# A change to a kernel

A Trainium2 kernel in raw Bass. Each change is traced through the code before it is run; then its result is given, and at the end why.

## The inputs

From the reference program:

~~~python
kernel_name = 'mk_xattn_ffn_d2_seqx_r2_98ad44'
~~~

The reference program's inputs, by name, type and shape:

~~~text
x: float32 [4, 1024, 512]
ctx_1024: float32 [4, 64, 512]
mask_BxS2_bf1: bool [4, 64]
L0_ffn_rhs: float32 [512, 512]
L1_xattn_Wq: float32 [512, 1024]
L1_xattn_Wk: float32 [512, 1024]
L1_xattn_Wv: float32 [512, 1024]
L1_xattn_Wo: float32 [1024, 512]
L1_xattn_inv_temp: float32 [16]
L1_ffn_router_w: float32 [2, 8, 512]
L1_ffn_router_b: float32 [2, 8]
L1_ffn_expert_w: float32 [2, 8, 512, 512]
L1_ffn_expert_b: float32 [2, 8, 512]
~~~

## The kernel

This version passes the check below. Parts that the changes do not touch are left out, as marked.

~~~python
import concourse.bass as bass
from concourse import mybir
from contextlib import ExitStack
P = 128
BATCH, SEQ, D = 4, 1024, 512
KV = 64
HEADS, DH = 16, 64
TOPK = 32
EXPERTS, LAYERS, CHOICES = 8, 2, 2
TOKENS = BATCH * SEQ
TILES = TOKENS // P
TPB = SEQ // P
DC = D // P
PAIRS = HEADS // 2
G = 2
GROUPS = TILES // G
GPB = GROUPS // BATCH
SLOTS = (CHOICES * TOKENS + EXPERTS * (P - 1)) // P
TOKEN_ZERO = TOKENS // 2
LN_EPS = 1e-5
NORM_EPS = 1e-8
# ... lines 22 to 24 left out
TAKEN = -3.4e38
# ... lines 26 to 35 left out
def wait_for(eng, sem, count):
    eng.wait_ge(sem, count)
    if not isinstance(count, int):
        eng.sem_inc(HELD["waited"], 1)
def free_slot(eng, released, t, depth, per=1):
    if not isinstance(t, int) or t >= depth:
        wait_for(eng, released, (t - depth + 1) * per)
def pipeline(eng, count, stages, slots=2):
    stages = [(stage[0], stage[1], stage[2] if len(stage) > 2 else count) for stage in stages]
    cuts = sorted({cut for lag, _, steps in stages for cut in (lag, min(lag + slots, lag + steps), lag + steps)})
    for a, b in zip(cuts, cuts[1:]):
        live = [(lag, stage) for lag, stage, steps in stages if lag <= a < lag + steps]
        def window(w, place):
            for lag, stage in live:
                stage(w - lag, (place - lag) % slots)
        looped = (b - a) // slots * slots if all(a - lag >= slots for lag, _ in live) else 0
        if looped >= 2 * slots:
            with eng.Fori(0, looped // slots) as body:
                for n in range(slots):
                    window(body * slots + (a + n), a + n)
            a += looped
        for w in range(a, b):
            window(w, w)
def build(nc, x, ctxT, ctx, mask, rhs, WqT, Wk, Wv, Wo, inv_temp, rwT, rb, ewT, eb, out):
    top = ExitStack()
    with top:
        def scope(recycle=False):
# ... lines 63 to 69 left out
            def sb(name, shape, dt=fp32):
                return stack.enter_context(nc.sbuf_tensor(name, shape, dt))
            def ps(name, shape, dt=fp32):
                return stack.enter_context(nc.psum_tensor(name, shape, dt))
            def sem(name):
                if not recycle:
                    return stack.enter_context(nc.semaphore(name))
                used.append(nc.alloc_semaphore(name))
                return used[-1]
            return stack, sb, ps, sem
        keep, sb, ps, sem = scope()
        top.enter_context(keep)
        X = sb("X", [P, TILES, D])
# ... lines 83 to 85 left out
        maskrow = sb("maskrow", [1, BATCH, HEADS // 2, KV], bf16)
# ... lines 87 to 89 left out
        made = nc.dram_tensor("made", (SLOTS * P, D), fp32, kind="Internal").ap()
        constants(nc, scope, ident, identb, mhalf, onesrow, maskrow, mask)
        attention, asb, _, _ = scope()
        with attention:
            KT = asb("KT", [P, PAIRS, BATCH * KV])
            VT = asb("VT", [P, PAIRS, BATCH * KV])
            wq = asb("wq", [P, DC, D], bf16)
            wscale = asb("wscale", [P, D])
            phase_a(nc, scope, X, x, ctxT, ctx, ident, mhalf, KT, VT, Wk, Wv, inv_temp, rhs, wq, wscale)
            phase_b(nc, scope, X, wq, wscale, identb, mhalf)
            phase_c(nc, scope, X, KT, VT, WqT, Wo, ident, mhalf, maskrow, onesrow)
        routing, rsb, _, _ = scope()
        with routing:
            R = Routing(rsb)
            W = rsb("expert_W", [P, EXPERTS, DC, D])
            for layer in range(LAYERS):
                route(nc, scope, R, layer, X, W, ident, mhalf, rwT, rb, ewT, hidden, made)
                experts(nc, scope, R, layer, W, ident, eb, hidden, made)
            combine(nc, scope, R, X, made, out)
def constants(nc, scope, ident, identb, mhalf, onesrow, maskrow, mask):
    stack, sb, ps, sem = scope()
    with stack:
        m8 = sb("m8", [1, BATCH, KV], u8)
# ... lines 113 to 117 left out
        def _(sp):
            sp.dma_start(m8[0:1, :, :], mask.rearrange("(o b) s -> o b s", o=1)).then_inc(mask_in, 16)
            sp.wait_ge(mask_in, 16)
# ... lines 121 to 131 left out
        def _(dve):
            dve.wait_ge(mask_in, 16)
            for n in range(HEADS // 2):
                dve.tensor_scalar(maskrow[0:1, :, n, :], m8[0:1, :, :], 1.0, -MASKED, ALU.subtract, ALU.mult)
def rstd_steps(pool, rstd, nmr, mv, mhalf, chain, base, done):
    pool.tensor_scalar(rstd, mv[:, :, 1], LN_EPS, None, ALU.add).then_inc(chain, 1)
    pool.tensor_scalar(nmr, mv[:, :, 0], -1.0, None, ALU.mult).then_inc(chain, 1)
# ... lines 139 to 141 left out
    pool.tensor_tensor(nmr, nmr, rstd, ALU.mult).then_inc(done, 1)
def phase_a(nc, scope, X, x, ctxT, ctx, ident, mhalf, KT, VT, Wk, Wv, inv_temp, rhs, wq, wscale):
    stack, sb, ps, sem = scope()
    with stack:
        DEEP = 4
        cT = sb("a_cT", [P, DC, BATCH * KV])
        cn = sb("a_cn", [KV, BATCH, D])
# ... lines 149 to 155 left out
        probs = sb("a_probs", [P, DEEP, G, KV])
        Z = sb("a_Z", [P, DEEP, G])
        rZ = sb("a_rZ", [P, DEEP, G])
        pT = sb("a_pT", [KV, DEEP, G, P])
        wk = sb("a_wk", [P, DC, HEADS * DH])
        wv = sb("a_wv", [P, DC, HEADS * DH])
        it = sb("a_it", [P, PAIRS])
# ... lines 163 to 173 left out
        c_in = sem("a_c_in")
        x_in = [sem(f"a_x_in{n}") for n in range(DEEP)]
# ... lines 176 to 193 left out
        it_in = sem("a_it_in")
        it_done = sem("a_it_done")
        k_mm = sem("a_k_mm")
        v_mm = sem("a_v_mm")
        k_out = sem("a_k_out")
        v_out = sem("a_v_out")
        w_chain = sem("a_w_chain")
        wabs_done = sem("a_wabs_done")
        wmax_done = sem("a_wmax_done")
        block = stack.enter_context(nc.Block())
        xv = x.rearrange("(t p) d -> p t d", p=P)
        S = psS[:, 0:G * KV].rearrange("p (g s) -> p g s", g=G)
# ... lines 206 to 214 stand in the diff
            pipeline(sp, GROUPS, [(0, load)], DEEP)
        AT = 3
        WT = 9
        @block.vector
        def _(dve):
            def stats(i, s):
                wait_for(dve, x_in[s], (i // DEEP + 1) * 16)
                free_slot(dve, rstd_done, i, DEEP)
                for g in range(G):
                    last = dve.bn_stats(bn[:, s, g, :], X[:, i * G + g, :])
                last.then_inc(bn_done, 1)
                wait_for(dve, bn_done, i + 1)
                for g in range(G):
                    last = dve.bn_aggr(mv[:, s, g, :], bn[:, s, g, :])
                last.then_inc(mv_done, 1)
            def row_max(i, s):
                wait_for(dve, s_mm, i + 1)
                free_slot(dve, p_done, i, DEEP)
                dve.tensor_reduce(nmax[:, s, :], S, AX.X, ALU.max, negate=True).then_inc(nmax_done, 1)
            def inverse(i, s):
                wait_for(dve, p_done, i + 1)
                free_slot(dve, x_done, i, DEEP)
                dve.reciprocal(rZ[:, s, :], Z[:, s, :]).then_inc(rZ_done, 1)
            def residual(i, s):
                wait_for(dve, o_mm, i + 1)
                wait_for(dve, rZ_done, i + 1)
                for g in range(G):
                    xt = X[:, i * G + g, :]
                    last = dve.scalar_tensor_tensor(xt, psO[:, g, :], rZ[:, s, g:g + 1], xt, ALU.mult, ALU.add)
                last.then_inc(x_done, 1)
            def copy_V(p, s):
                wait_for(dve, v_mm, p + 1)
                dve.tensor_copy(VT[:, bass.ds(p, 1), :].rearrange("p o n -> p (o n)"),
                                psV[:, 0:BATCH * KV]).then_inc(v_out, 1)
            def quantize_rhs(n, s):
                if n == 0:
                    dve.wait_ge(w_in, 16)
                    dve.tensor_reduce(wabs[:, :], w[:, :, :].rearrange("p k n -> p n k"), AX.X, ALU.max,
                                      apply_absolute_value=True).then_inc(wabs_done, 1)
                if n == 1:
                    dve.wait_ge(wmax_done, 1)
                    dve.tensor_scalar(wscale[:, :], wmax[:, :], 1e-12, 1.0 / INT8_MAX, ALU.max,
                                      ALU.mult).then_inc(w_chain, 1)
                    dve.wait_ge(w_chain, 1)
                    dve.reciprocal(winv[:, :], wscale[:, :]).then_inc(w_chain, 1)
                if n == 2:
                    dve.wait_ge(w_chain, 2)
                    for k in range(DC):
                        dve.tensor_tensor(w[:, k, :], w[:, k, :], winv[:, :], ALU.mult).then_inc(w_chain, 1)
# ... lines 264 to 273 left out
            dve.tensor_scalar(it8[:, :], it[:, :], DH ** -0.5, None, ALU.mult).then_inc(it_done, 1)
            pipeline(dve, GROUPS, [(4, row_max), (0, stats), (5, inverse), (6, residual), (AT, copy_V, PAIRS),
                                   (WT, quantize_rhs, 6)], DEEP)
        @block.gpsimd
        def _(pool):
            def rstds(i, s):
# ... lines 280 to 286 left out
            pipeline(pool, GROUPS, [(0, rstds), (WT, reduce_rhs, 1)], DEEP)
        @block.scalar
        def _(act):
            def norm(i, s):
                wait_for(act, rstd_done, i + 1)
                free_slot(act, yT_mm, i, 2)
                for g in range(G):
                    last = act.activation(y[:, s % 2, g, :], X[:, i * G + g, :], ACT.Identity,
                                          bias=nmr[:, s, g:g + 1], scale=rstd[:, s, g:g + 1])
                last.then_inc(y_done, 1)
            def copy_yT(i, s):
                wait_for(act, yT_mm, i + 1)
                free_slot(act, s_mm, i, 2)
                act.activation(yT[:, s % 2, :, :, :], psT[:, :, :, :], ACT.Copy).then_inc(yT_done, 1)
            def exps(i, s):
                wait_for(act, nmax_done, i + 1)
                free_slot(act, pT_mm, i, DEEP)
                free_slot(act, rZ_done, i, DEEP)
                for g in range(G):
                    last = act.activation(probs[:, s, g, :], S[:, g, :], ACT.Exp, bias=nmax[:, s, g:g + 1],
                                          accum_out=Z[:, s, g:g + 1])
                last.then_inc(p_done, 1)
            def copy_pT(i, s):
                wait_for(act, pT_mm, i + 1)
                free_slot(act, o_mm, i, DEEP)
                act.activation(pT[:, s, :, :], PT, ACT.Copy).then_inc(pT_done, 1)
            def copy_K(p, s):
                wait_for(act, k_mm, p + 1)
# ... lines 315 to 320 stand in the diff
            act.wait_ge(it_done, 1)
            pipeline(act, GROUPS, [(1, norm), (2, copy_yT), (4, exps), (5, copy_pT), (AT, copy_K, PAIRS)], DEEP)
        @block.tensor
        def _(pe):
            pe.wait_ge(c_in, 32)
            def transpose_y(i, s):
                wait_for(pe, y_done, i + 1)
                free_slot(pe, yT_done, i, 1)
                for g in range(G):
                    for k in range(DC):
                        mm = pe.transpose(psT[:, g, k, :], y[:, s % 2, g, k * P:(k + 1) * P], ident[:, :])
                mm.then_inc(yT_mm, 1)
            def scores(i, s):
                wait_for(pe, yT_done, i + 1)
                free_slot(pe, p_done, i, 1)
                for g in range(G):
                    for k in range(DC):
                        mm = pe.matmul(S[:, g, :], yT[:, s % 2, g, k, :],
                                       cT[:, k, bass.ds((i // GPB) * KV, KV)], start=(k == 0), stop=(k == DC - 1))
# ... lines 340 to 352 left out
            def keys_values(p, s):
                for weights, acc, loaded, done, released in ((wk, psK, wk_in, k_mm, k_out), (wv, psV, wv_in, v_mm, v_out)):
                    if isinstance(p, int) and p == 0:
                        pe.wait_ge(loaded, 16)
                    free_slot(pe, released, p, 1)
                    for k in range(DC):
                        mm = pe.matmul(acc[:, 0:BATCH * KV], weights[:, k, p * P:(p + 1) * P], cT[:, k, :],
                                       start=(k == 0), stop=(k == DC - 1))
                    mm.then_inc(done, 1)
            pipeline(pe, GROUPS, [(2, transpose_y), (5, transpose_p), (6, values), (3, scores), (AT, keys_values, PAIRS)],
                     DEEP)
def phase_b(nc, scope, X, wq, wscale, identb, mhalf):
    stack, sb, ps, sem = scope()
    with stack:
# ... lines 367 to 398 left out
        def _(dve):
            dve.memset(minus_round[:, :], -ROUND).then_inc(constant, 1)
            def stats(i, s):
                free_slot(dve, rstd_done, i, DEEP)
                for g in range(G):
                    last = dve.bn_stats(bn[:, s, g, :], X[:, i * G + g, :])
                last.then_inc(bn_done, 1)
                wait_for(dve, bn_done, i + 1)
                for g in range(G):
                    last = dve.bn_aggr(mv[:, s, g, :], bn[:, s, g, :])
                last.then_inc(mv_done, 1)
            def quantize(i, s):
                wait_for(dve, y_done, i + 1)
                dve.tensor_reduce(amax[:, s, :], y[:, s, :, :], AX.X, ALU.max,
                                  apply_absolute_value=True).then_inc(sc_chain, 1)
                wait_for(dve, sc_chain, i * 4 + 1)
                dve.tensor_scalar(scale[:, i % (2 * DEEP), :], amax[:, s, :], 1e-12, 1.0 / INT8_MAX, ALU.max,
                                  ALU.mult).then_inc(sc_chain, 1)
# ... lines 417 to 419 left out
                for g in range(G):
                    yt = y[:, s, g, :]
                    last = dve.tensor_scalar(yt, yt, inv[:, s, g:g + 1], INT8_MAX, ALU.mult, ALU.min)
                last.then_inc(sc_chain, 1)
# ... lines 424 to 426 left out
            def rescale(i, s):
                wait_for(dve, o_mm, i + 1)
                free_slot(dve, x_done, i, 2)
                for g in range(G):
                    last = dve.scalar_tensor_tensor(delta[:, s % 2, g, :], psO[:, s % 2, g, :],
                                                    scale[:, i % (2 * DEEP), g:g + 1], wscale[:, :], ALU.mult, ALU.mult)
                last.then_inc(d_done, 1)
            pipeline(dve, GROUPS, [(0, stats), (5, rescale), (2, quantize)], DEEP)
        @block.gpsimd
        def _(pool):
            def rstds(i, s):
# ... lines 438 to 441 left out
            def residual(i, s):
                wait_for(pool, d_done, i + 1)
                xt = X[:, bass.ds(i * G, G), :]
                pool.tensor_tensor(xt, delta[:, s % 2, :, :], xt, ALU.add).then_inc(x_done, 1)
            pipeline(pool, GROUPS, [(6, residual), (0, rstds)], DEEP)
        @block.scalar
        def _(act):
            def norm(i, s):
                wait_for(act, rstd_done, i + 1)
                free_slot(act, q_done, i, DEEP)
                for g in range(G):
                    last = act.activation(y[:, s, g, :], X[:, i * G + g, :], ACT.Identity,
                                          bias=nmr[:, s, g:g + 1], scale=rstd[:, s, g:g + 1])
                last.then_inc(y_done, 1)
# ... lines 456 to 460 left out
            def copy_qT(i, s):
                wait_for(act, qT_mm, i + 1)
                free_slot(act, o_mm, i, 2)
                act.activation(qT[:, s % 2, :, :, :], psT[:, s % 2, :, :, :], ACT.Copy).then_inc(qT_done, 1)
            act.wait_ge(constant, 1)
            pipeline(act, GROUPS, [(1, norm), (4, copy_qT), (3, unround)], DEEP)
        @block.tensor
        def _(pe):
# ... lines 469 to 483 left out
            pipeline(pe, GROUPS, [(4, transpose_q), (4, product)], DEEP)
def phase_c(nc, scope, X, KT, VT, WqT, Wo, ident, mhalf, maskrow, onesrow):
    stack, sb, ps, sem = scope()
    with stack:
        HK = KV // 2
        M = sb("c_M", [P, 2, DC, HEADS * KV])
# ... lines 490 to 493 left out
        wo = sb("c_wo", [P, 2, D])
        bn = sb("c_bn", [P, 2, 1, 6])
        mv = sb("c_mv", [P, 2, 1, 2])
        rstd = sb("c_rstd", [P, 2, 1])
        nmr = sb("c_nmr", [P, 2, 1])
        y = sb("c_y", [P, D])
        yT = sb("c_yT", [P, 2, DC, P])
        S = sb("c_S", [P, 2, HEADS, KV])
        nmax = sb("c_nmax", [P, HEADS])
        SN = sb("c_SN", [P, HEADS, HK])
        W = sb("c_W", [P, 2, HEADS, HK])
        top = sb("c_top", [P, 2, HEADS, HK // 2 + 1])
# ... lines 506 to 512 stand in the diff
        aT = sb("c_aT", [P, PAIRS, P])
        psY = ps("c_psY", [P, DC, P])
        psS = ps("c_psS", [P, HEADS, KV])
        psA = ps("c_psA", [P, PAIRS, P])
        psO = ps("c_psO", [P, D])
        psM = ps("c_psM", [P, DC, P])
        psU = ps("c_psU", [P, D])
        wq_in = [sem(f"c_wq_in{n}") for n in range(2)]
        wo_in = [sem(f"c_wo_in{n}") for n in range(2)]
        blocks_zero = sem("c_blocks_zero")
        kb_done = sem("c_kb_done")
        vb_done = sem("c_vb_done")
        m_mm = sem("c_m_mm")
        m_done = sem("c_m_done")
        u_mm = sem("c_u_mm")
        u_done = sem("c_u_done")
        bn_done = sem("c_bn_done")
        mv_done = sem("c_mv_done")
        chain = sem("c_chain")
        rstd_done = sem("c_rstd_done")
        y_done = sem("c_y_done")
        yT_mm = sem("c_yT_mm")
        yT_done = sem("c_yT_done")
        s_mm = sem("c_s_mm")
        s_done = sem("c_s_done")
# ... lines 538 to 543 stand in the diff
        rden_done = sem("c_rden_done")
        a_done = sem("c_a_done")
        aT_mm = sem("c_aT_mm")
        aT_done = sem("c_aT_done")
        o_mm = sem("c_o_mm")
        x_done = sem("c_x_done")
        block = stack.enter_context(nc.Block())
        HALF = HEADS // 2
        STEPS = 11
        PREPS = BATCH * PAIRS
        @block.sync
        def _(sp):
            def load_wq(u, s):
                free_slot(sp, m_mm, u, 2)
                sp.dma_start(wq[:, s, :], WqT[bass.ds((u % PAIRS) * P, P), :]).then_inc(wq_in[s], 16)
            def load_wo(u, s):
                free_slot(sp, u_mm, u, 2)
                sp.dma_start(wo[:, s, :], Wo[bass.ds((u % PAIRS) * P, P), :]).then_inc(wo_in[s], 16)
            pipeline(sp, PREPS, [(-8, load_wq), (-5, load_wo)])
        @block.vector
        def _(dve):
            def stats(t, s):
                free_slot(dve, rstd_done, t, 2)
                dve.bn_stats(bn[:, s, 0, :], X[:, t, :]).then_inc(bn_done, 1)
                wait_for(dve, bn_done, t + 1)
                dve.bn_aggr(mv[:, s, 0, :], bn[:, s, 0, :]).then_inc(mv_done, 1)
            def residual(t, s):
                wait_for(dve, o_mm, t + 1)
                dve.tensor_tensor(X[:, t, :], psO[:, :], X[:, t, :], ALU.add).then_inc(x_done, 1)
            def eights(first, step):
                for n in range(2):
                    wait_for(dve, topk, first + 2 * step + n + 2)
                    for h in range(HEADS):
                        at = n + 8 * (step // 2)
                        eight = top[:, n, h, at:at + 8]
                        if step == 1:
                            last = dve.match_replace(W[:, n, h, :], eight, W[:, n, h, :], TAKEN)
                        else:
                            last = dve.max(eight, W[:, n, h, :])
                    last.then_inc(topk, 1)
            def pair(t, s):
                first = t * STEPS
                wait_for(dve, s_done, t + 1)
                free_slot(dve, e_done, t, 1)
                low, neg_high = S[:, s, :, 0:HK], SN[:, :, :]
                dve.scalar_tensor_tensor(W[:, 0, :, :], low, -1.0, neg_high, ALU.mult, ALU.min).then_inc(topk, 1)
                dve.scalar_tensor_tensor(W[:, 1, :, :], neg_high, -1.0, low, ALU.mult, ALU.min).then_inc(topk, 1)
                wait_for(dve, topk, first + 1)
                dve.tensor_reduce(nmax[:, :], W[:, 0, :, :], AX.X, ALU.min).then_inc(topk, 1)
                eights(first, 0)
            def select(t, s):
                first = t * STEPS
                eights(first, 1)
                eights(first, 2)
                wait_for(dve, topk, first + 9)
                dve.scalar_tensor_tensor(cut[:, :, :], top[:, 0, :, :], -1.0, top[:, 1, :, :], ALU.mult,
# ... lines 600 to 614 stand in the diff
                dve.reciprocal(rden[:, :], den[:, :]).then_inc(rden_done, 1)
# ... lines 616 to 622 stand in the diff
                wait_for(pool, mv_done, t + 1)
                free_slot(pool, y_done, t, 2)
                rstd_steps(pool, rstd[:, s, :], nmr[:, s, :], mv[:, s, :, :], mhalf[:, 0:1],
                           chain, t * 3, rstd_done)
# ... lines 627 to 642 stand in the diff
                wait_for(act, rstd_done, t + 1)
                free_slot(act, yT_mm, t, 1)
                act.activation(y[:, :], X[:, t, :], ACT.Identity, bias=nmr[:, s, :],
                               scale=rstd[:, s, :]).then_inc(y_done, 1)
            def copy_yT(t, s):
                wait_for(act, yT_mm, t + 1)
                free_slot(act, s_mm, t, 2)
                act.activation(yT[:, s, :, :], psY[:, :, :], ACT.Copy).then_inc(yT_done, 1)
            def copy_M(u, s):
                wait_for(act, m_mm, u + 1)
                act.activation(M[:, (u // PAIRS) % 2, :, bass.ds((u % PAIRS) * P, P)], psM[:, :, :],
                               ACT.Copy).then_inc(m_done, 1)
            def copy_U(u, s):
                wait_for(act, u_mm, u + 1)
# ... lines 657 to 675 stand in the diff
                act.activation(S[:, s, :, :], psS[:, :, :], ACT.Copy).then_inc(s_done, 1)
            def spread(u, s, T, B, used, done):
                free_slot(act, used, u, 2)
                for h in range(2):
                    at = slice(h * DH, (h + 1) * DH)
                    last = act.activation(B[at, s, at], T[at, u % PAIRS, bass.ds((u // PAIRS) * KV, KV)],
                                          ACT.Copy)
                last.then_inc(done, 1)
            def spread_K(u, s):
                spread(u, s, KT, KB, m_mm, kb_done)
# ... lines 686 to 692 stand in the diff
            def scores(t, s):
                wait_for(pe, yT_done, t + 1)
                wait_for(pe, m_done, (t // TPB) * PAIRS + PAIRS)
                free_slot(pe, s_done, t, 1)
                for n in range(2):
                    half = psS[:, n * HALF:(n + 1) * HALF, :]
                    pe.matmul(half, onesrow[:, :], maskrow[:, t // TPB, :, :], start=True, stop=False)
                    for k in range(DC):
                        mm = pe.matmul(half, yT[:, s, k, :], M[:, (t // TPB) % 2, k, n * 512:(n + 1) * 512],
                                       start=False, stop=(k == DC - 1))
                mm.then_inc(s_mm, 1)
            def make_M(u, s):
# ... lines 705 to 722 left out
            def transpose_a(t, s):
                wait_for(pe, a_done, t + 1)
                free_slot(pe, aT_done, t, 1)
                a = E[:, s, :, :].rearrange("p h s -> p (h s)")
# ... lines 727 to 737 left out
            pipeline(pe, TILES, [(5, transpose_a), (2, scores), (5, values), (1, transpose_y), (-7, make_M),
                                 (-4, make_U)])
class Routing:
    def __init__(self, sb):
# ... lines 742 to 744 left out
        self.follows = sb("r_follows", [P, EXPERTS, TILES])
        self.token = sb("r_token", [P, TILES])
        self.lane = sb("r_lane", [P, P], fp16)
        self.first = sb("r_first", [P, SLOTS], fp16)
        self.pos = sb("r_pos", [P, TILES, CHOICES], u32)
        self.tokens = sb("r_tokens", [P, SLOTS], u32)
        self.expert_of = sb("r_expert_of", [1, SLOTS], i32)
def gather_rows(pool, done, R, t, s, idx, picked, rows, made):
    pool.tensor_copy(idx[:, s, :, :], R.pos[:, bass.ds(t * G, G), :]).then_inc(picked, 1)
    wait_for(pool, picked, t + 1)
    for g in range(G):
        for c in range(CHOICES):
            pool.indirect_dma_start(rows[:, s, g, c, :], None, made,
                                    bass.IndirectOffsetOnAxis(ap=idx[:, s, g, c:c + 1], axis=0)).then_inc(done[s], 16)
def route(nc, scope, R, layer, X, W, ident, mhalf, rwT, rb, ewT, hidden, made):
    stack, sb, ps, sem = scope(recycle=True)
    with stack:
        L = f"r{layer}_"
        DEEP = 4
        PICKS = TILES * CHOICES
        CHUNK = 8
        CHUNKS = PICKS // CHUNK
# ... lines 767 to 769 left out
        rows = sb(L + "rows", [P, DEEP, G, CHOICES, D])
        h = rows[:, :, :, 0, :]
        hT = sb(L + "hT", [P, 2, G, DC, P])
        logits = sb(L + "logits", [P, TILES, EXPERTS])
        best = sb(L + "best", [P, TILES, 8])
        which = sb(L + "which", [P, TILES, 8], u32)
        whichf = sb(L + "whichf", [P, TILES, CHOICES])
        hot = sb(L + "hot", [P, TILES, CHOICES, EXPERTS])
        chosen = sb(L + "chosen", [P, TILES, EXPERTS], bf16)
        perm = sb(L + "perm", [P, EXPERTS, TILES])
        upto = sb(L + "upto", [P, EXPERTS, TILES])
        row = sb(L + "row", [P, TILES, EXPERTS])
# ... lines 782 to 787 left out
        past = sb(L + "past", [1, SLOTS, EXPERTS])
        npast = sb(L + "npast", [1, SLOTS])
# ... lines 790 to 792 left out
        tile_f = sb(L + "tile_f", [P, PICKS])
        lane_hot = sb(L + "lane_hot", [P, 2, CHUNK, P], fp16)
        slot_hot = sb(L + "slot_hot", [P, 2, CHUNK, SLOTS], fp16)
        slot_tok = sb(L + "slot_tok", [P, 2, CHUNK, SLOTS], fp16)
# ... lines 797 to 799 left out
        psR = ps(L + "psR", [P, 2, TILES * EXPERTS])
        psI = ps(L + "psI", [P, 512])
        made_const = sem(L + "const")
        w_in = sem(L + "w_in")
        W_in = sem(L + "W_in")
        h_done = sem(L + "h_done")
        h_out = [sem(L + f"h_out{n}") for n in range(DEEP)]
        hT_mm = sem(L + "hT_mm")
        hT_done = sem(L + "hT_done")
        l_mm = sem(L + "l_mm")
        l_done = sem(L + "l_done")
        turned = sem(L + "turned")
        top = sem(L + "top")
# ... lines 813 to 818 stand in the diff
        LT = psE[0:EXPERTS, 0:G * P].rearrange("e (g p) -> e g p", g=G)
        RW = psR[:, 0, :].rearrange("p (t e) -> p t e", t=TILES)
        NT = psR[:, 1, :].rearrange("p (t e) -> p t e", t=TILES)
        if layer == 0:
            bn = sb(L + "bn", [P, DEEP, G, 6])
            mv = sb(L + "mv", [P, DEEP, G, 2])
            rstd = sb(L + "rstd", [P, DEEP, G])
            nmr = sb(L + "nmr", [P, DEEP, G])
            bn_done = sem(L + "bn_done")
            mv_done = sem(L + "mv_done")
            chain = sem(L + "rstd_chain")
            rstd_done = sem(L + "rstd_done")
        else:
            idx = sb(L + "idx", [P, DEEP, G, CHOICES], u32)
# ... lines 833 to 836 left out
        def free_rows(eng, i, s):
            free_slot(eng, hT_mm, i, DEEP)
            if not isinstance(i, int) or i >= DEEP:
                wait_for(eng, h_out[s], (i // DEEP) * 16)
        @block.sync
        def _(sp):
            sp.dma_start(rw[:, :, :], rwT[layer].rearrange("(k p) e -> p k e", p=P)).then_inc(w_in, 16)
            sp.dma_start(rbc[:, :], rb[layer:layer + 1, :].rearrange("o e -> e o")).then_inc(w_in, 16)
            def store_h(i, s):
                wait_for(sp, h_done, i + 1)
                sp.dma_start(hv[:, bass.ds(i * G, G), :], h[:, s, :, :]).then_inc(h_out[s], 16)
            def load_W(i, s):
                if s % 2 == 0:
                    e = i // 2
                    sp.dma_start(W[:, bass.ds(e, 1), :, :],
                                 ewT[layer][bass.ds(e, 1), :, :].rearrange("e (k p) n -> p e k n", p=P)).then_inc(W_in, 16)
            pipeline(sp, GROUPS, [(0, store_h), (0, load_W)], DEEP)
            for n in range(DEEP):
                sp.wait_ge(h_out[n], GROUPS // DEEP * 16)
            sp.wait_ge(W_in, EXPERTS * 16)
        @block.vector
        def _(dve):
            def stats(i, s):
                free_slot(dve, rstd_done, i, DEEP)
                for g in range(G):
                    last = dve.bn_stats(bn[:, s, g, :], X[:, i * G + g, :])
                last.then_inc(bn_done, 1)
                wait_for(dve, bn_done, i + 1)
                for g in range(G):
                    last = dve.bn_aggr(mv[:, s, g, :], bn[:, s, g, :])
                last.then_inc(mv_done, 1)
            def add_outputs(i, s):
                wait_for(dve, rows_in[s], (i // DEEP + 1) * (G * CHOICES * 16))
                dve.tensor_tensor(h[:, s, :, :], rows[:, s, :, 0, :], rows[:, s, :, 1, :], ALU.add).then_inc(h_done, 1)
            def spread(values, shape, axis):
                return values.unsqueeze(axis).to_broadcast(shape)
            dve.memset(one[:, :], 1.0).then_inc(c, 1)
            pipeline(dve, GROUPS, [(0, stats if layer == 0 else add_outputs)], DEEP)
# ... lines 875 to 877 left out
            for t in range(TILES):
                last = dve.max(best[:, t, :], logits[:, t, :])
            last.then_inc(top, 1)
            dve.wait_ge(top, 2)
            for t in range(TILES):
                last = dve.max_index(which[:, t, :], best[:, t, :], logits[:, t, :])
            last.then_inc(top, 1)
            dve.wait_ge(top, 3)
            dve.tensor_copy(whichf[:, :, :], which[:, :, 0:CHOICES]).then_inc(top, 1)
            dve.wait_ge(top, 4)
            shape = [P, PICKS, EXPERTS]
            dve.tensor_tensor(hot[:, :, :, :].rearrange("p t c e -> p (t c) e"), spread(R.eid[:, :], shape, 1),
                              spread(whichf[:, :, :].rearrange("p t c -> p (t c)"), shape, 2),
                              ALU.is_equal).then_inc(top, 1)
# ... lines 892 to 896 left out
            dve.tensor_tensor_scan(upto[:, :, :].rearrange("p e t -> p (e t)"),
                                   R.follows[:, :, :].rearrange("p e t -> p (e t)"),
                                   perm[:, :, :].rearrange("p e t -> p (e t)"), 0.0, ALU.mult, ALU.add).then_inc(c, 1)
            dve.wait_ge(c, 3)
            dve.tensor_scalar(n_pad[:, :], upto[:, :, TILES - 1], float(P - 1), None, ALU.add).then_inc(c, 1)
# ... lines 902 to 907 left out
            dve.tensor_tensor_scan(ends[:, :], one[:, :], filled[:, :], 0.0, ALU.mult, ALU.add).then_inc(c, 1)
            dve.wait_ge(c, 8)
            dve.tensor_tensor(starts[:, :], ends[:, :], filled[:, :], ALU.subtract).then_inc(c, 1)
            shape = [1, SLOTS, EXPERTS]
            dve.tensor_tensor(past[:, :, :], spread(ends[0:1, :], shape, 1), spread(R.first[0:1, :], shape, 2),
                              ALU.is_le).then_inc(c, 1)
            dve.wait_ge(c, 9)
            dve.tensor_tensor(perm[:, :, :], perm[:, :, :], spread(starts[:, :], [P, EXPERTS, TILES], 2),
# ... lines 916 to 919 left out
            for n in range(CHOICES):
                dve.tensor_tensor(hot[:, :, n, :], hot[:, :, n, :], row[:, :, :], ALU.mult).then_inc(c, 1)
            dve.wait_ge(c, 12 + CHOICES)
            dve.tensor_reduce(rowf[:, :], hot[:, :, :, :].rearrange("p t c e -> p (t c) e"), AX.X, ALU.add).then_inc(c, 1)
            dve.wait_ge(c, 13 + CHOICES)
            dve.tensor_copy(R.pos[:, :, :].rearrange("p t c -> p (t c)"), rowf[:, :]).then_inc(c, 1)
            dve.wait_ge(c, 14 + CHOICES)
            dve.tensor_scalar(lane_i[:, :], R.pos[:, :, :].rearrange("p t c -> p (t c)"), P - 1, None,
                              ALU.bitwise_and).then_inc(c, 1)
            dve.wait_ge(c, 15 + CHOICES)
            dve.tensor_copy(lane_f[:, :], lane_i[:, :]).then_inc(c, 1)
            dve.wait_ge(c, 16 + CHOICES)
            dve.tensor_tensor(tile_f[:, :], rowf[:, :], lane_f[:, :], ALU.subtract).then_inc(c, 1)
            dve.wait_ge(c, 17 + CHOICES)
            for n in range(CHUNKS):
# ... lines 935 to 950 stand in the diff
            dve.wait_ge(i_mm, CHUNKS)
            dve.tensor_scalar(R.tokens[:, :], psI[:, 0:SLOTS], float(TOKEN_ZERO), None, ALU.add)
        @block.gpsimd
        def _(pool):
            if layer == 0:
                pool.memset(R.ones[:, :], 1.0).then_inc(made_const, 1)
                pool.memset(R.follows[:, :, :], 1.0).then_inc(made_const, 1)
                for out, step, size, base, lane in ((R.eid, 1, EXPERTS, 0, 0), (R.token, P, TILES, -TOKEN_ZERO, 1),
                                                    (R.lane, 1, P, 0, 0), (R.first, P, SLOTS, 0, 0)):
                    pool.iota(out[:, :], [[step, size]], base=base, channel_multiplier=lane,
                              allow_small_or_imprecise_dtypes=True).then_inc(made_const, 1)
                pool.wait_ge(made_const, 6)
                pool.affine_select(out=R.tri[:, :], in_=R.ones[:, :], compare_op=ALU.is_gt, fill=0.0, base=0,
                                   pattern=[[1, P]], channel_multiplier=-1).then_inc(made_const, 1)
                pool.memset(R.follows[:, :, 0:1], 0.0).then_inc(made_const, 1)
            def rstds(i, s):
                wait_for(pool, mv_done, i + 1)
                free_slot(pool, h_done, i, DEEP)
                rstd_steps(pool, rstd[:, s, :], nmr[:, s, :], mv[:, s, :, :], mhalf[:, 0:G], chain, i * 3, rstd_done)
            def fetch(i, s):
# ... lines 971 to 976 stand in the diff
                wait_for(act, rstd_done, i + 1)
                free_rows(act, i, s)
                for g in range(G):
                    last = act.activation(h[:, s, g, :], X[:, i * G + g, :], ACT.Identity,
                                          bias=nmr[:, s, g:g + 1], scale=rstd[:, s, g:g + 1])
                last.then_inc(h_done, 1)
            def copy_hT(i, s):
                wait_for(act, hT_mm, i + 1)
                free_slot(act, l_mm, i, 2)
                act.activation(hT[:, s % 2, :, :, :], psT[:, s % 2, :, :, :], ACT.Copy).then_inc(hT_done, 1)
            def copy_logits(i, s):
                wait_for(act, l_mm, i + 1)
# ... lines 989 to 991 left out
            pipeline(act, GROUPS, [(1, norm), (2, copy_hT), (3, copy_logits)] if layer == 0 else
                     [(0, copy_hT), (1, copy_logits)], DEEP)
        @block.tensor
        def _(pe):
# ... lines 996 to 1008 left out
                for k in range(DC):
                    mm = pe.matmul(LT, rw[:, k, :], hT[:, s % 2, :, k, :], start=(k == 0), stop=(k == DC - 1))
                mm.then_inc(l_mm, 1)
            def turn(i, s):
                wait_for(pe, l_done, i + 1)
                for g in range(G):
                    mm = pe.matmul(psL[:, bass.ds((i * G + g) * EXPERTS, EXPERTS)], logT[:, s % 2, g, :],
                                   ident[0:EXPERTS, 0:EXPERTS], start=True, stop=True)
                mm.then_inc(turned, 1)
            pipeline(pe, GROUPS, [(0, transpose_h), (1, logit), (2, turn)], DEEP)
            pe.wait_ge(chosen_done, 1)
            marks = chosen[:, :, :].rearrange("p t e -> p (t e)")
# ... lines 1021 to 1027 stand in the diff
                mm.then_inc(i_mm, 1)
def experts(nc, scope, R, layer, W, ident, eb, hidden, made):
    stack, sb, ps, sem = scope(recycle=True)
    with stack:
        L = f"e{layer}_"
        DEEP = 4
        bias = sb(L + "bias", [P, EXPERTS, D])
        idx = sb(L + "idx", [P, DEEP], u32)
        rows = sb(L + "rows", [P, DEEP, D])
        rT = sb(L + "rT", [P, 2, DC, P])
        y = sb(L + "y", [P, DEEP, D])
        psT = ps(L + "psT", [P, 2, DC, P])
# ... lines 1040 to 1050 left out
        def _(sp):
            sp.dma_start(bias[:, :, :], eb[layer:layer + 1, :, :].to_broadcast([P, EXPERTS, D])).then_inc(bias_in, 16)
            slot = made.rearrange("(t p) d -> t p d", p=P)
            def store(t, s):
                wait_for(sp, y_done, t + 1)
                sp.dma_start(slot[bass.ds(t, 1), :, :].rearrange("o p d -> (o p) d"), y[:, s, :]).then_inc(y_out[s], 16)
            pipeline(sp, SLOTS, [(0, store)], DEEP)
            for n in range(DEEP):
                sp.wait_ge(y_out[n], (SLOTS - n + DEEP - 1) // DEEP * 16)
        @block.vector
        def _(dve):
            dve.wait_ge(bias_in, 16)
            def add_bias(t, s):
                e = dve.value_load(R.expert_of[0:1, bass.ds(t, 1)], min_val=0, max_val=EXPERTS - 1)
                wait_for(dve, o_mm, t + 1)
                if not isinstance(t, int) or t >= DEEP:
# ... lines 1067 to 1069 left out
            pipeline(dve, SLOTS, [(0, add_bias)], DEEP)
        @block.gpsimd
        def _(pool):
            def fetch(t, s):
                free_slot(pool, rT_mm, t, DEEP)
                pool.tensor_copy(idx[:, s:s + 1], R.tokens[:, bass.ds(t, 1)]).then_inc(picked, 1)
# ... lines 1076 to 1078 left out
            pipeline(pool, SLOTS, [(0, fetch)], DEEP)
        @block.scalar
        def _(act):
            def copy_rT(t, s):
                wait_for(act, rT_mm, t + 1)
                free_slot(act, o_mm, t, 2)
                act.activation(rT[:, s % 2, :, :], psT[:, s % 2, :, :], ACT.Copy).then_inc(rT_done, 1)
            pipeline(act, SLOTS, [(0, copy_rT)], DEEP)
        @block.tensor
        def _(pe):
# ... lines 1089 to 1094 left out
            def product(t, s):
                e = pe.value_load(R.expert_of[0:1, bass.ds(t, 1)], min_val=0, max_val=EXPERTS - 1)
# ... lines 1097 to 1103 left out
            pipeline(pe, SLOTS, [(0, transpose_rows), (1, product)], DEEP)
def combine(nc, scope, R, X, made, out):
    stack, sb, ps, sem = scope()
    with stack:
        DEEP = 4
        idx = sb("o_idx", [P, DEEP, G, CHOICES], u32)
        rows = sb("o_rows", [P, DEEP, G, CHOICES, D])
# ... lines 1111 to 1118 left out
        def _(pool):
            def fetch(i, s):
                if not isinstance(i, int) or i >= DEEP:
                    wait_for(pool, y_out[s], (i // DEEP) * 16)
                gather_rows(pool, rows_in, R, i, s, idx, picked, rows, made)
            pipeline(pool, GROUPS, [(0, fetch)], DEEP)
        @block.vector
        def _(dve):
            def add(i, s):
                wait_for(dve, rows_in[s], (i // DEEP + 1) * (G * CHOICES * 16))
# ... lines 1129 to 1131 left out
                dve.tensor_tensor(y, y, X[:, bass.ds(i * G, G), :], ALU.add).then_inc(y_done, 1)
            pipeline(dve, GROUPS, [(0, add)], DEEP)
        @block.sync
        def _(sp):
            def store(i, s):
                wait_for(sp, y_done, i + 1)
                sp.dma_start(ov[:, bass.ds(i * G, G), :], rows[:, s, :, 0, :]).then_inc(y_out[s], 16)
            pipeline(sp, GROUPS, [(0, store)], DEEP)
            for n in range(DEEP):
                sp.wait_ge(y_out[n], GROUPS // DEEP * 16)
def kernel(x, ctx_1024, mask_BxS2_bf1, L0_ffn_rhs, L1_xattn_Wq, L1_xattn_Wk, L1_xattn_Wv, L1_xattn_Wo,
# ... lines 1143 to 1146 left out
    ctx = np.asarray(ctx_1024).reshape(BATCH * KV, D)
# ... lines 1148 to 1165 left out
    for name, a in laid.items():
        a = np.ascontiguousarray(a)
        arrays["in_" + name] = a
        args.append(nc.dram_tensor("in_" + name, a.shape, mybir.dt.from_np(a.dtype), kind="ExternalInput").ap())
# ... lines 1170 to 1173 left out
~~~

## The check

Each version is built for the chip and then run in the instruction-level simulator with its race detector on. The run must end, and the outputs must be finite and agree with the reference within bounds. A version can fail by a data race, a semaphore race, a deadlock, NaN or inf, wrong values, a read of memory that it has not written, or a refusal by the build. The simulator fills memory that was never written with NaN and refuses most reads of bytes that still belong to an earlier tile.

## Change 1, to the kernel above

~~~diff
--- before.py
+++ after.py
@@ -206,9 +206,13 @@
         PT = psP[0:KV, 0:G * P].rearrange("p (g s) -> p g s", g=G)
         @block.sync
         def _(sp):
+            sp.dma_start(X[:, 0:G, :], xv[:, 0:G, :]).then_inc(x_in[0], 16)
             sp.dma_start(cT[:, :, :], ctxT.rearrange("(k p) n -> p k n", p=P)).then_inc(c_in, 16)
+            sp.dma_start(X[:, G:2 * G, :], xv[:, G:2 * G, :]).then_inc(x_in[1], 16)
             sp.dma_start(cn[:, :, :], ctx.rearrange("(b s) d -> s b d", b=BATCH)).then_inc(c_in, 16)
             def load(i, s):
+                if isinstance(i, int) and i < 2:
+                    return
                 if not isinstance(i, int) or i >= DEEP:
                     wait_for(sp, x_in[s], (i // DEEP) * 16)
                 sp.dma_start(X[:, bass.ds(i * G, G), :], xv[:, bass.ds(i * G, G), :]).then_inc(x_in[s], 16)
@@ -315,6 +319,7 @@
                 act.activation(KT[:, bass.ds(p, 1), :].rearrange("p o n -> p (o n)"), psK[:, 0:BATCH * KV],
                                ACT.Copy, scale=it8[:, bass.ds(p, 1)]).then_inc(k_out, 1)
             act.dma_start(it[:, :], inv_temp).then_inc(it_in, 16)
+            act.wait_ge(x_in[0], 16)
             act.dma_start(wk[:, :, :], Wk.rearrange("(k p) n -> p k n", p=P)).then_inc(wk_in, 16)
             act.dma_start(wv[:, :, :], Wv.rearrange("(k p) n -> p k n", p=P)).then_inc(wv_in, 16)
             act.dma_start(w[:, :, :], rhs.rearrange("(k p) n -> p k n", p=P)).then_inc(w_in, 16)
@@ -506,7 +511,7 @@
         cut = sb("c_cut", [P, HEADS, HK // 2 + 1])
         least = sb("c_least", [P, HEADS])
         E = sb("c_E", [P, 2, HEADS, KV])
-        Z = sb("c_Z", [P, HEADS])
+        Z = sb("c_Z", [P, 2, HEADS])
         kept = sb("c_kept", [P, HEADS])
         den = sb("c_den", [P, HEADS])
         rden = sb("c_rden", [P, HEADS])
@@ -538,6 +543,8 @@
         pads_done = sem("c_pads_done")
         topk = sem("c_topk")
         e_done = sem("c_e_done")
+        marked = sem("c_marked")
+        dropped = sem("c_dropped")
         kept_done = sem("c_kept_done")
         den_chain = sem("c_den_chain")
         den_done = sem("c_den_done")
@@ -600,15 +607,12 @@
                                          ALU.min).then_inc(topk, 1)
                 wait_for(dve, topk, first + 10)
                 dve.tensor_reduce(least[:, :], cut[:, :, :], AX.X, ALU.max).then_inc(topk, 1)
-            def keep_top(t, s):
+            def mark(t, s):
+                wait_for(dve, topk, (t + 1) * STEPS)
                 wait_for(dve, e_done, t + 1)
-                wait_for(dve, topk, (t + 1) * STEPS)
-                free_slot(dve, den_done, t, 1)
-                for h in range(HEADS):
-                    e = E[:, s, h, :]
-                    last = dve.scalar_tensor_tensor(e, S[:, s, h, :], least[:, h:h + 1], e,
-                                                    ALU.is_ge, ALU.mult, accum_out=kept[:, h:h + 1])
-                last.then_inc(kept_done, 1)
+                scores = S[:, s, :, :]
+                dve.tensor_tensor(scores, scores, least[:, :].unsqueeze(2).to_broadcast([P, HEADS, KV]),
+                                  ALU.is_ge).then_inc(marked, 1)
             def inverse(t, s):
                 wait_for(dve, den_done, t + 1)
                 free_slot(dve, a_done, t, 1)
@@ -616,7 +620,7 @@
             dve.memset(top[:, 0, :, HK // 2:], TAKEN).then_inc(pads_done, 1)
             dve.memset(top[:, 1, :, 0:1], -TAKEN).then_inc(pads_done, 1)
             dve.wait_ge(pads_done, 2)
-            pipeline(dve, TILES, [(0, stats), (3, pair), (6, residual), (4, inverse), (3, select), (3, keep_top)])
+            pipeline(dve, TILES, [(0, stats), (3, pair), (6, residual), (3, select), (4, inverse), (3, mark)])
         @block.gpsimd
         def _(pool):
             def rstds(t, s):
@@ -627,16 +631,20 @@
             def denominator(t, s):
                 wait_for(pool, kept_done, t + 1)
                 free_slot(pool, rden_done, t, 1)
-                pool.tensor_scalar(den[:, :], Z[:, :], NORM_EPS, None, ALU.mult).then_inc(den_chain, 1)
+                pool.tensor_scalar(den[:, :], Z[:, s, :], NORM_EPS, None, ALU.mult).then_inc(den_chain, 1)
                 wait_for(pool, den_chain, t + 1)
                 pool.tensor_tensor(den[:, :], den[:, :], kept[:, :], ALU.add).then_inc(den_done, 1)
+            def drop(t, s):
+                wait_for(pool, marked, t + 1)
+                e = E[:, s, :, :]
+                pool.tensor_tensor(e, e, S[:, s, :, :], ALU.mult).then_inc(dropped, 1)
             def normalize(t, s):
                 wait_for(pool, rden_done, t + 1)
                 e = E[:, s, :, :]
                 pool.tensor_tensor(e, e, rden[:, :].unsqueeze(2).to_broadcast([P, HEADS, KV]), ALU.mult).then_inc(a_done, 1)
             pool.memset(KB[:, :, :], 0.0).then_inc(blocks_zero, 1)
             pool.memset(VB[:, :, :], 0.0).then_inc(blocks_zero, 1)
-            pipeline(pool, TILES, [(0, rstds), (4, normalize), (3, denominator)])
+            pipeline(pool, TILES, [(0, rstds), (4, denominator), (4, normalize), (3, drop)])
         @block.scalar
         def _(act):
             def norm(t, s):
@@ -657,19 +665,26 @@
                 act.activation(U[:, (u // PAIRS) % 2, u % PAIRS, :], psU[:, :], ACT.Copy).then_inc(u_done, 1)
             def exps(t, s):
                 wait_for(act, topk, t * STEPS + 3)
-                free_slot(act, den_done, t, 1)
+                free_slot(act, den_done, t, 2)
                 free_slot(act, aT_mm, t, 2)
                 for h in range(HEADS):
                     last = act.activation(E[:, s, h, :], S[:, s, h, :], ACT.Exp, bias=nmax[:, h:h + 1],
-                                          accum_out=Z[:, h:h + 1])
+                                          accum_out=Z[:, s, h:h + 1])
                 last.then_inc(e_done, 1)
+            def sums(t, s):
+                wait_for(act, dropped, t + 1)
+                free_slot(act, den_done, t, 1)
+                for h in range(HEADS):
+                    e = E[:, s, h, :]
+                    last = act.activation(e, e, ACT.Copy, accum_out=kept[:, h:h + 1])
+                last.then_inc(kept_done, 1)
             def copy_aT(t, s):
                 wait_for(act, aT_mm, t + 1)
                 free_slot(act, o_mm, t, 1)
                 act.activation(aT[:, :, :], psA[:, :, :], ACT.Copy).then_inc(aT_done, 1)
             def copy_S(t, s):
                 wait_for(act, s_mm, t + 1)
-                free_slot(act, kept_done, t, 2)
+                free_slot(act, dropped, t, 2)
                 if not isinstance(t, int) or t >= 1:
                     wait_for(act, topk, t * STEPS - 9)
                 act.activation(SN[:, :, :], psS[:, :, HK:], ACT.Copy, scale=-1.0)
@@ -686,7 +701,7 @@
             def spread_V(u, s):
                 spread(u, s, VT, VB, u_mm, vb_done)
             act.wait_ge(blocks_zero, 2)
-            pipeline(act, TILES, [(5, copy_aT), (-8, spread_K), (-5, spread_V), (1, norm), (3, exps), (2, copy_S),
+            pipeline(act, TILES, [(5, copy_aT), (-8, spread_K), (-5, spread_V), (1, norm), (4, sums), (3, exps), (2, copy_S),
                                   (1, copy_yT), (-7, copy_M), (-4, copy_U)])
         @block.tensor
         def _(pe):
@@ -813,6 +828,8 @@
         chosen_done = sem(L + "chosen_done")
         n_mm = sem(L + "n_mm")
         c = sem(L + "chain")
+        slot_found = sem(L + "slot_found")
+        lane_done = sem(L + "lane_done")
         slot_done = sem(L + "slot_done")
         i_mm = sem(L + "i_mm")
         LG = psL[:, 0:TILES * EXPERTS].rearrange("p (t e) -> p t e", t=TILES)
@@ -935,16 +952,11 @@
                 free_slot(dve, i_mm, n, 2)
                 part = slice(n * CHUNK, (n + 1) * CHUNK)
                 shape = [P, CHUNK, SLOTS]
-                numbers = R.token[:, n * CHUNK // CHOICES:(n + 1) * CHUNK // CHOICES]
                 dve.tensor_tensor(slot_hot[:, n % 2, :, :], spread(R.first[:, :], shape, 1),
-                                  spread(tile_f[:, part], shape, 2), ALU.is_equal).then_inc(slot_done, 1)
-                dve.tensor_tensor(lane_hot[:, n % 2, :, :], spread(R.lane[:, :], [P, CHUNK, P], 1),
+                                  spread(tile_f[:, part], shape, 2), ALU.is_equal).then_inc(slot_found, 1)
+                last = dve.tensor_tensor(lane_hot[:, n % 2, :, :], spread(R.lane[:, :], [P, CHUNK, P], 1),
                                   spread(lane_f[:, part], [P, CHUNK, P], 2), ALU.is_equal)
-                dve.wait_ge(slot_done, 2 * n + 1)
-                each = [P, CHUNK // CHOICES, CHOICES, SLOTS]
-                dve.tensor_tensor(slot_tok[:, n % 2, :, :].rearrange("p (t c) s -> p t c s", c=CHOICES),
-                                  slot_hot[:, n % 2, :, :].rearrange("p (t c) s -> p t c s", c=CHOICES),
-                                  numbers.unsqueeze(2).unsqueeze(3).to_broadcast(each), ALU.mult).then_inc(slot_done, 1)
+                last.then_inc(lane_done, 1)
             dve.tensor_reduce(npast[:, :], past[:, :, :], AX.X, ALU.add).then_inc(c, 1)
             dve.wait_ge(c, 18 + CHOICES)
             dve.tensor_scalar(R.expert_of[:, :], npast[:, :], float(EXPERTS - 1), None, ALU.min)
@@ -971,6 +983,14 @@
                 free_rows(pool, i, s)
                 gather_rows(pool, rows_in, R, i, s, idx, picked, rows, made)
             pipeline(pool, GROUPS, [(0, rstds if layer == 0 else fetch)], DEEP)
+            for n in range(CHUNKS):
+                pool.wait_ge(slot_found, n + 1)
+                free_slot(pool, i_mm, n, 2)
+                each = [P, CHUNK // CHOICES, CHOICES, SLOTS]
+                numbers = R.token[:, n * CHUNK // CHOICES:(n + 1) * CHUNK // CHOICES]
+                pool.tensor_tensor(slot_tok[:, n % 2, :, :].rearrange("p (t c) s -> p t c s", c=CHOICES),
+                                   slot_hot[:, n % 2, :, :].rearrange("p (t c) s -> p t c s", c=CHOICES),
+                                   numbers.unsqueeze(2).unsqueeze(3).to_broadcast(each), ALU.mult).then_inc(slot_done, 1)
         @block.scalar
         def _(act):
             def norm(i, s):
@@ -1021,7 +1041,8 @@
             pe.matmul(psR[:, 0, :], R.tri[:, :], marks, start=True, stop=True)
             pe.matmul(psR[:, 1, :], R.ones[:, :], marks, start=True, stop=True).then_inc(n_mm, 1)
             for n in range(CHUNKS):
-                pe.wait_ge(slot_done, 2 * n + 2)
+                pe.wait_ge(slot_done, n + 1)
+                pe.wait_ge(lane_done, n + 1)
                 for i in range(CHUNK):
                     mm = pe.matmul(psI[:, 0:SLOTS], lane_hot[:, n % 2, i, :], slot_tok[:, n % 2, i, :],
                                    start=(n == 0 and i == 0), stop=(n == CHUNKS - 1 and i == CHUNK - 1))
~~~

### Trace

1. The diff in order.
 - Phase A sync: groups 0 and 1 of X load first, on x_in[0] and x_in[1]; `load` skips i < 2.
 - Phase A scalar: new `act.wait_ge(x_in[0], 16)` before the weight loads.
 - Phase C: Z gains two slots; semaphores `marked` and `dropped` are new.
 - DVE: `keep_top` becomes `mark` (S becomes a 0/1 mask); `inverse` moves behind `select`.
 - Pool: `denominator` reads Z[:, s, :] and moves to lag 4; `drop` (E times S) is new at lag 3.
 - Act: `sums` at lag 4 writes kept; `exps` waits den_done at depth 2; `copy_S` waits `dropped`.
 - Route: `slot_found` and `lane_done` are new; the slot_tok product moves to Pool; PE waits on two semaphores.

2. Phase A loads. GROUPS = 16, DEEP = 4. The first cut runs 0..3 as Python integers, so i = 0 and 1 return and i = 2 and 3 issue on x_in[2] and x_in[3]. At i = 4, `wait_for(sp, x_in[s], (i // DEEP) * 16)` asks x_in[0] >= 16, which the hoisted load supplies; i = 5 asks the same of x_in[1]. The last, i = 15, asks 48 of x_in[3]. Each slot gets four loads, 64 in all, so stats(12) finds its 64. c_in still receives two increments for PE's 32.

3. Can act's wait for 16 on x_in[0] be met by a mixture of two DMAs? The Trainium skill's DMA page warns of this when two in flight share a semaphore. The group-4 load is issued only after SP has seen 16, so only the first DMA can bring the count there. The load precedes everything else on SP and waits for nothing, so act cannot hang.

4. DVE topk counts for `mark`. `pair` adds 3, eights(0) adds 2, eights(1) and eights(2) add 4, cut adds 1 and least adds 1: 11 = STEPS. At t = 0 `mark` waits topk 11 and e_done 1. The first covers `least` and the reads of S by `pair`; the second covers exps(0)'s reads of S. `tensor_tensor(scores, scores, least broadcast, is_ge)` has SBUF operands starting at partition 0 and writes 1.0 or 0.0. Every reader of the original scores has finished.

5. `drop(t)` waits marked t+1. E was finished before e_done, which DVE waited for before incrementing marked, so the write of E is ordered. Both operands are in SBUF, legal for Pool. On consecutive Pool instructions the Trainium skill's GPSIMD page warns of reads across cores; here drop(t) comes behind normalize(t-1), which works on the other slot of E.

6. Reuse of S. copy_S(t) now waits dropped >= t-1, so drop(t-2), the last reader of slot t%2, has finished. At t = 2 that is 1, at t = 31 it is 30. mark(t-2)'s write comes before that drop. `SN` keeps its wait, topk (t-1)*11 + 2, past both scalar_tensor_tensor reads. This closes.

7. Is Z or kept overwritten early? exps(t) waits den_done >= t-1, so denominator(t-2) has read Z slot t%2. sums(t) waits den_done >= t, so denominator(t-1) has read kept. denominator(t) waits kept_done t+1; sums(t) followed dropped, marked and e_done for t, so Z[:, s, :] is written too. Every `s` for t is t mod 2, since `(place - lag) % slots` is used by both engines.

8. den, rden and E. denominator(t) waits rden_done >= t before writing den; inverse(t) waits a_done >= t before writing rden. normalize(t) waits rden_done t+1, which follows kept_done, so sums(t) has left E. exps(t) waits aT_mm >= t-1, so transpose_a(t-2) has read E slot t%2 before it is rewritten. `sums` uses an in-place Copy whose accumulator output goes to kept; ACTIVATE offers that output, and the Copy leaves E unchanged.

9. Could `least` be rewritten under mark? The next writer is select(t+1) on DVE, after waits on topk increments of instructions issued behind mark. The memory page states that VectorE's queue is strict FIFO; select's cut and least steps also wait for topk counts from those later instructions. nmax is protected by `free_slot(dve, e_done, t, 1)` in pair.

10. Could the new order form a cycle? Take window w.
 - DVE: stats(w), pair(w-3), residual(w-6), select(w-3), inverse(w-4), mark(w-3).
 - Pool: rstds(w), denominator(w-4), normalize(w-4), drop(w-3).
 - Act: copy_aT(w-5), spreads, norm(w-1), sums(w-4), exps(w-3), copy_S(w-2), the rest.
 inverse(w-4) needs denominator(w-4), which needs sums(w-4), all in window w. sums needs drop(w-4), in Pool's window w-1, which needs mark(w-4), in DVE's window w-1. Ahead of sums, copy_aT(w-5) needs transpose_a(w-5), first in PE's window, fed by normalize(w-5) of window w-1. norm(w-1) needs rstds(w-1), also one window back. rstds(w) needs only stats(w), first on DVE. No edge leads back to inverse or mark of window w.

11. The other same-window chain: exps(w-3) needs topk 11t+3 from pair(w-3), ahead of inverse; pair needs exps(w-4) and copy_S(w-3), both in act's window w-1. copy_S(w-2) needs drop(w-4) of window w-1 and pair(w-3). Numerically w = 7: inverse(3) needs sums(3), which needs drop(3) of window 6. At the tail, t = 31 runs mark and drop in window 34, sums, denominator, inverse and normalize in 35. No wait lacks its increment.

12. Route. CHUNKS = 64 / 8 = 8. DVE at n waits i_mm >= n-1 from n = 2, writes slot_hot and increments slot_found, writes lane_hot and increments lane_done. Pool waits slot_found n+1 and i_mm n-1, writes slot_tok, increments slot_done. PE waits slot_done n+1 and lane_done n+1. At n = 0 all thresholds are 1; at n = 7 they are 8, except i_mm's, which is 6.

13. The removed `dve.wait_ge(slot_done, 2 * n + 1)` guarded only the product. Does slot_hot[0] at n = 2 overwrite Pool's input? i_mm 1 follows PE's wait for slot_done 1, so Pool's product has completed. lane_hot and slot_tok have i_mm too. The later reads of past and npast rely on c, not slot_done.

14. Pool's operands: R.token comes from an iota before `pool.wait_ge(made_const, 6)`, the sixth of two memsets and four iotas. Layer 1 reads it from a finished block. The view [P, 4, 2, 71] has three free dims and SBUF operands only; values lie within ±2048, exact in fp16. Pool's earlier pipeline needs nothing from these chunks, so the loop is reached.

15. Growth is 64 bytes per partition in Z plus a few semaphores. The riskiest access is mark's in-place overwrite of S, closed by `wait_for(dve, e_done, t + 1)` ahead and by `free_slot(act, dropped, t, 2)` behind. The left-out lines hold nothing on which a found suspicion depends. The forecast is a pass, with the residual risk in an unseen build rule.

Verdict before the run: it passes the check (chance of passing: 87 in 100).

### Result

The version passed the check.

## Why change 1 passed

A near version failed with a semaphore race:

~~~text
SemaphoreRace: Activation (I-623) waits for semaphore $104 a_c_in >= 16, which can be met by SP (I-96) (incremented it to 16) and also by SP (I-98) (incremented it to 32): on hardware the wait may pass after either.
~~~

From that version to this one:

~~~diff
--- before.py
+++ after.py
@@ -320,5 +320,5 @@
                                ACT.Copy, scale=it8[:, bass.ds(p, 1)]).then_inc(k_out, 1)
             act.dma_start(it[:, :], inv_temp).then_inc(it_in, 16)
-            act.wait_ge(c_in, 16)
+            act.wait_ge(x_in[0], 16)
             act.dma_start(wk[:, :, :], Wk.rearrange("(k p) n -> p k n", p=P)).then_inc(wk_in, 16)
             act.dma_start(wv[:, :, :], Wv.rearrange("(k p) n -> p k n", p=P)).then_inc(wv_in, 16)
~~~

The easiest place to break was the new gate on the Activation queue before the `wk`, `wv` and `w` loads: a wait for a partial DMA count. `act.wait_ge(x_in[0], 16)` holds because only one DMA can bring `x_in[0]` to 16. SP issues `X[:, 0:G, :]` on it once. The next load on that semaphore, i = 4, stands behind `wait_for(sp, x_in[s], (i // DEEP) * 16)`, which asks for 16 first. The second load, i = 1, goes to `x_in[1]`.

The near version differs in this one line, `act.wait_ge(c_in, 16)`. SP puts two increments of 16 on `c_in`, for `cT` and `cn`, with no wait between them. The message names that wait, I-623, and says it can be met by I-96 or by I-98. The rule is in the message: a wait that either of two increments can meet is a semaphore race. The Trainium skill's DMA page gives the ground, since two DMAs in flight on one semaphore complete engine by engine and mix their counts. PE's `pe.wait_ge(c_in, 32)` asks for the full total, so that wait is not ambiguous.

In phase C, `wait_for(dve, e_done, t + 1)` and `free_slot(act, dropped, t, 2)` enclose the overwrite of S. In the routing, `slot_found`, `lane_done` and `slot_done` each have one producing engine.

On a chip. No chip run of this version is shown, and a pass in the simulator leaves that open.

The trace in hindsight. The forecast was right, and step 3 decided it: it asked whether a mixture of two DMAs could meet act's wait and closed it with SP's own wait before the group-4 load.

Step 10 is false at "rstds(w) needs only stats(w)". `rstds` also runs `free_slot(pool, y_done, t, 2)`, so from t = 2 it needs `y_done` >= t - 1. That is norm(w-2), which act runs in window w-1, so no cycle arises.

Step 15 ranked the overwrite of S as the riskiest access; the near run failed at the weight gate instead.

The pass settles for the simulator the doubts over a cycle in steps 10 and 11 and over an unseen build rule. Step 8 takes `aT_mm` as the end of `transpose_a`, whose increment is in the left-out lines 727 to 737.

To carry over. When a change gates an engine on a DMA semaphore below its final total, list every DMA that increments it and check that each increment the gate does not count is ordered after the gate's wait or after the increments that it counts.
